# A change to a kernel

A Trainium2 kernel in raw Bass. Each change is traced through the code before it is run; then its result is given, and at the end why.

## The inputs

From the reference program:

~~~python
kernel_name = 'mk_seq_postln_d2_jaxref_r8_61a16f'
~~~

The reference program's inputs, by name, type and shape:

~~~text
L0_attn_hidden_states: float32 [4, 1024, 128]
L0_attn_Wq: float32 [128, 128]
L0_attn_Wk: float32 [128, 128]
L0_attn_Wv: float32 [128, 128]
L0_attn_conv_q: float32 [128, 4]
L0_attn_conv_k: float32 [128, 4]
L0_attn_conv_v: float32 [128, 4]
L0_attn_Wb: float32 [4, 128]
L0_attn_Wmix: float32 [4, 128]
L0_attn_norm_w: float32 [32]
L0_attn_Wo: float32 [128, 128]
L0_ffn_router_w: float32 [8, 128]
L0_ffn_w1: float32 [8, 256, 128]
L0_ffn_w2: float32 [8, 128, 256]
L1_attn_a_param: float32 [128]
L1_attn_w_in: float32 [8, 16, 16]
L1_attn_w_a: float32 [8, 16, 16]
L1_ffn_w1_w: float32 [512, 128]
L1_ffn_w1_s: float32 [512]
L1_ffn_w2_w: float32 [512, 128]
L1_ffn_w2_s: float32 [512]
L1_ffn_h1_w: float32 [512, 512]
L1_ffn_h1_s: float32 [512]
L1_ffn_h2_w: float32 [512, 512]
L1_ffn_h2_s: float32 [512]
L1_ffn_w3_w: float32 [128, 512]
L1_ffn_w3_s: float32 [128]
~~~

## The kernel

This version passes the check below. Parts that the changes do not touch are left out, as marked.

~~~python
from contextlib import ExitStack
import numpy as np
import concourse.bass as bass
import concourse.mybir as mybir
from concourse.alu_op_type import AluOpType as ALU
F32 = mybir.dt.float32
F32R = mybir.dt.float32r
U32 = mybir.dt.uint32
ACT = mybir.ActivationFunctionType
AX = mybir.AxisListType
B, L, D = 4, 1024, 128
NH, DK, C = 4, 32, 32
TOK = 128
NT = L // TOK
W = B * TOK
CN = TOK // C
CT = B * CN
NC = NT * CT
TAPS = 4
HALO = TAPS - 1
E, HID = 8, 256
HC = HID // 128
FF = 512
FC = FF // 128
LN_EPS, RMS_EPS, L2_EPS = 1e-5, 1e-5, 1e-6
WF = 2 * FF + 2 * FC * FF + FC * 128
WM = 2 * E * HID
PIECE = 512
NPIECE = (WM + WF) // PIECE
# ... lines 30 to 35 stand in the diff
N_CONST = C_SEL + E
V_S1, V_S2, V_HS1, V_HS2, V_S3, V_NORM, V_AP = 0, 4, 8, 12, 16, 17, 18
V_EPS, V_L2E, N_VEC = 19, 20, 21
def build(nc, io):
    ctx = ExitStack()
    with ctx:
        top = [(nc.sbuf_base + 63) // 64 * 64]
        def cols(shape):
            n = 4
            for d in shape[1:]:
                n *= d
            return (n + 31) // 32 * 32
        def over(name, shape, dt, at):
            return nc.alloc_sbuf_tensor_at(name, shape, dt, offset=at)
        def sb(name, shape, dt=F32):
            at = top[0]
            top[0] += cols(shape)
            return over(name, shape, dt, at)
        def ps(name):
            return ctx.enter_context(nc.psum_tensor(name, [128, 512], F32))
        def sem(name):
            return ctx.enter_context(nc.semaphore(name))
        cst = sb("cst", [128, N_CONST])
        vec = sb("vec", [128, N_VEC])
        ident = cst[:, C_ID:C_ID + 128]
        mean_w = cst[:, C_MEAN:C_MEAN + 128]
        head_w = cst[:, C_HEAD:C_HEAD + 128]
        causal = cst[:, C_CAUSAL:C_CAUSAL + 32]
        eye = cst[:, C_EYE:C_EYE + 32]
        centre_w = sb("centre_w", [128, 128])
        sel = sb("sel", [128, E], F32R)
        s3row = sb("s3row", [128, 128]); wsum = sb("wsum", [128, 24])
        wsm = sb("wsm", [128, 5, 128])
        wr = sb("wr", [128, E])
        beta_tok = sb("beta_tok", [128, NC])
        lg = sb("lg", [128, B, E]); mx = sb("mx", [128, B, 8]); mi = sb("mi", [128, B, 8], U32)
        mf = sb("mf", [128, B, 2]); gw = sb("gw", [128, B, 2]); gt2 = sb("gt2", [128, B, 2, E])
        gate = sb("gate", [128, B, E]); iota = sb("iota", [128, E])
# ... lines 74 to 97 left out
        texp = sb("texp", [128, 2, B, NH, C])
        spread = sb("spread", [128, 8, NH, C])
        sexp = sb("sexp", [128, B, NH, DK])
# ... lines 101 to 116 left out
        i1 = at_wfl
        kkp = over("kkp", [128, 2 * CT, C], F32, at_fa)
        apm02 = over("apm", [128, C, C], F32, at_fa + 4096)
        apms = [apm02, over("apm1", [128, C, C], F32, at_wfl - 4 * WF + 8192), apm02, over("apm3", [128, C, C], F32, at_xth)]
        tpms = [over("tpm", [128, C, C], F32, at_fa + 8192), over("tpm3", [128, C, C], F32, at_xs)]
        ttps = [over("ttp", [128, 2 * CT, C], F32, at_fa + 12288), over("ttp3", [128, 2 * CT, C], F32, at_xth)]
        ws.append(over("ws1", [128, PIECE], F32, temps + 6144))
        bank = [ps(f"bank{i}") for i in range(8)]
        xsh = [xth, over("xth1", [128, B, TOK + HALO], F32R, temps)]
        xsl = [xtl, over("xtl1", [128, B, TOK + HALO], F32R, temps + 2112)]
        pk1, pk2 = (over(n, [128, CT, NPACK, C], F32, at) for n, at in (("pk1", i1), ("pk2", at_fb)))
        pks = [pk, pk1, pk2, pk1] + [pk2] * 4
        kq = [[a1[:, :], a2[:, :]], [over(n, [128, W], F32, at_fb + 12288 + 2048 * i)[:, :] for i, n in enumerate(("k1", "q1"))]]
        squ = [[a3[:, :], a4[:, :]], [hf[:, 0, :], hf[:, 1, :]]]
        btanh = [a5[:, :], yg[:, 0, :]]
        btran = [oT[:, :], yg[:, 1, :]]
        kspread = [[spread[:, :, :, :], texp[:, :, :, :, :].rearrange("p s b h c -> p (s b) h c")],
                   [gb[:, :, :].rearrange("p s (g h c) -> p (s g) h c", h=NH, c=C),
                    over("spread1", [128, 8, NH, C], F32, at_fb + 12288)[:, :, :, :]]]
        O_G, O_U, O_H1, O_H2, O_W3 = 0, FF, 2 * FF, 2 * FF + FC * FF, 2 * FF + 2 * FC * FF
        O_UP, O_DN = 0, E * HID
        NM = WM // PIECE
        def up_or_down(p):
            return (O_DN + p * PIECE) % WM
        def dense_part(p):
            return O_W3 if p == NM else 3072 + (p - NM - 1) * PIECE if p < NM + 5 else (p - NM - 5) * PIECE
        def buf_of(p):
            return ws[PIECE_BUF[p]]
        def loaded(p):
            return S[f"ws_in{PIECE_BUF[p]}"], 16 * (PIECE_BUF[:p].count(PIECE_BUF[p]) + 1)
        CENTRED = tuple(range((WM - O_DN) // PIECE)) + (NM,)
        def part_of(p, moe, ff):
            o = up_or_down(p) if p < NM else dense_part(p)
            return (moe if p < NM else ff)[:, o:o + PIECE]
        def high_of(p):
            return part_of(p, wmh, wfh)
        def low_of(p):
            return part_of(p, wml, wfl)
# ... lines 155 to 161 stand in the diff
            mixl_done mix_act mix_o o_ready osq_done oss_done ors_done og_done wo_done x1_hi
            r_done lg_ready tk1 tk2 tk3 tk4 tk5 th_done tk6 tk7 gate_ready gtp_done gt_hi gt_ready
            gbp_done gb_ready up_done gelu_done hi1 lo0 lo1 dn_done yg_ready acc_ready
            lru_proj lru_t lru_a lru_m lru_l lru_mult lru_gx lru_b lru_scan hst_ready x3_hi x3_ready
            g_done u_done g_act glu_f glu_hi fa_ready h1_done h1_act h1_hi fb_ready h2_done h2_act h2_hi f2_ready
            w3_done out_stored""".split()
        S = {n: sem(n) for n in names}
        for n in "1234":
            for k in ("d", "sq", "var", "rs", "x"):
                S[k + n] = sem(f"ln{n}_{k}")
        S["y3"], S["mu3"] = sem("ln3_y"), sem("ln3_mu")
        START = """m2_done wu_ready qp_step os_done s_ready o_copied x1 d2
            dn_done lo0 lo1 gelu_done yg_ready acc_ready gb_ready w3_done gt_ready rs3 d3 lg_ready mix_act
            hst_ready out_stored fa_ready h1_done h2_done fb_ready x4 o_ready rs4 d4 x3_ready
            g_act glu_f""".split()
        CREDIT = {n: 1 for n in START}
        def after(name, n):
            return S[name], n + CREDIT.get(name, 0)
        block = ctx.enter_context(nc.Block())
        V, A, P, G = nc.vector, nc.scalar, nc.tensor, nc.gpsimd
        def rep(ap, axis, n):
            shape = list(ap.shape)
            shape[axis] = n
            return ap.broadcast_to(shape)
        def heads(n):
            return rep(cst[:, C_HEAD:C_HEAD + 128].rearrange("p (o h c) -> p o h c", o=1, h=NH), 1, n)
        def f32(ap):
            return ap.bitcast(F32)
        def by_seq(ap):
            return ap.rearrange("p (b n) -> p b n", b=B)
        LN_EXP, LN, SILU = "natural_log_exp_and_others", "natural_log", "silu_and_others"
        def by_chunk(ap):
            return ap.rearrange("p (c i) -> p c i", c=CT)
        def need(eng, name, n):
            if n > 0:
                eng.wait_ge(S[name], n)
        def slot(t):
            return 1 if t % 2 == 0 or t >= LEAD else 0
# ... lines 200 to 238 left out
        def _(sp):
# ... lines 240 to 253 left out
            def load_xs(t):
                need(sp, "beta_proj", t)
# ... lines 256 to 262 left out
            def store_pack(t):
                c0 = 0
                need(sp, "kt_done", t + 1)
                need(sp, "vt_done", t + 1)
                if t > LEAD:
# ... lines 268 to 270 left out
                    sp.dma_start(io["pack"][:, t * CT:t * CT + c0, :, :], pks[t][:, 0:c0, 1:, :])\
# ... lines 272 to 274 left out
                sp.dma_start(io["pack"][:, t * CT + c0:(t + 1) * CT, :, :], pks[t][:, c0:, 1:, :])\
# ... lines 276 to 323 left out
            def dense(m, a, f, inv=0):
                if isinstance(m, int) and m == 0:
# ... lines 326 to 331 left out
            def tails(f, m, a, l, inv=0):
                if a is not None and (not isinstance(a, int) or a < NT - 1):
                    if isinstance(a, int) and a == 3:
# ... lines 335 to 341 left out
        def _(pe):
# ... lines 343 to 345 left out
                mm(out, wh, xl, start=start, stop=False)
                mm(out, wl, xh, start=False, stop=False)
                return mm(out, wh, xh, start=False, stop=stop)
            def flat(ap):
                return ap.rearrange("p h c -> p (h c)")
            def beta(t):
                pe.wait_ge(S["xs_in"], 16 * t + 16)
                if t < LEAD:
                    need(pe, "bt_ready", t)
                elif t != LEAD + 1:
                    need(pe, "gram_read", 2 * t)
                    if t == NT - 1:
                        pe.wait_ge(*after("gb_ready", E))
                mm(by_seq(bank[beta_bank(t)][:, :]), wsm[:, 0, :], xs[:, :, HALO:HALO + TOK]).then_inc(S["beta_proj"], 1)
            def project(t, m):
                pe.wait_ge(S["xt_ready"], t + 1)
                if t < LEAD:
                    need(pe, "qkv_act", 3 * (t - 1) + m + 1)
                elif m < 2:
                    need(pe, "rs_ln", 2 * (t - 1) + m + 1)
                    if t == NT - 1:
                        pe.wait_ge(*after("gelu_done", 3 * E))
                elif t != LEAD + 1:
                    need(pe, "gram_read", 2 * (t - 1) + 1)
                    if t == NT - 1:
                        pe.wait_ge(*after("yg_ready", E))
                o = project_bank(t, m)
                xh, xl = xsh[x_slot(t)], xsl[x_slot(t)]
                for k in range(TAPS):
                    i = mm3(by_seq(bank[o][:, :]), wtaph[:, m, k, :], wtapl[:, m, k, :],
                            xh[:, :, k:k + TOK], xl[:, :, k:k + TOK], start=k == 0, stop=k == TAPS - 1)
                i.then_inc(S["qkv_proj"], 1)
            def squares(t):
                for m in range(2):
                    pe.wait_ge(S["sq_done"], 2 * t + m + 1)
                    if t > 1:
                        need(pe, "rs_ln", 2 * (t - 1) + m + 1)
# ... lines 383 to 389 stand in the diff
                if t >= LEAD and t != LEAD + 1:
                    pe.wait_ge(*((S["bt_ready"], t + 1) if g else (S["qkv_act"], 3 * t + 3)))
                for c in range(8):
                    i = mm(bank[6 + g][:, c * 64:(c + 1) * 64], flat(kspread[slot(t)][g][:, c, :, :]),
                           flat(pks[t][:, g * 8 + c, SK:SQ + 1, :]))
                i.then_inc(S["gram_done"], 1)
            pe.wait_ge(S["w_in"], 32)
            pe.wait_ge(S["wtap_done"], 1)
            beta(0)
            for m in range(3):
                project(0, m)
            pe.wait_ge(S["cst_in"], 16)
            mm(bank[6][:, 0:D], vec[:, V_S3:V_S3 + 1].broadcast_to([128, 128]), ident).then_inc(S["s3_row"], 1)
            pe.wait_ge(S["s3_read"], 1)
            squares(0)
            beta(1)
            project(1, 0)
            project(1, 1)
            squares(1)
            project(1, 2)
            beta(2)
            project(2, 0)
            gram(0, 0)
            gram(0, 1)
            project(2, 1)
            gram(1, 0)
            gram(1, 1)
            project(2, 2)
            for t in range(2, LEAD):
                squares(t)
                if t + 1 < LEAD:
                    beta(t + 1)
                    for m in range(3):
                        project(t + 1, m)
                gram(t, 0)
                gram(t, 1)
            pe.wait_ge(S["s_zero"], 1)
            pe.wait_ge(S["fw_in"], 32)
            pe.wait_ge(S["qkv_act"], 3 * LEAD)
# ... lines 429 to 568 left out
            def dense(m, a, f, inv=0):
                if a is not None:
                    pe.wait_ge(*after("lg_ready", a))
                    if isinstance(m, int) and m == 0:
                        pe.wait_ge(S["qkv_act"], 3 * (LEAD + 2))
                        pe.wait_ge(S["bt_ready"], LEAD + 2)
                    delta_wu(a, 0)
                if isinstance(m, int) and m in (0, 1):
                    pe.wait_ge(S["ws_lo"], WM // PIECE)
                    pe.wait_ge(S["rs_ln"], 2 * (LEAD + 2 + m))
                for e in range(E):
                    if m is not None:
                        up(m, e)
                        if isinstance(m, int) and m in (0, 1) and e == 0:
# ... lines 583 to 627 left out
            def tails(f, m, a, l, inv=0):
                if f is not None:
                    last = f + 2 if m is not None else NT
                    if isinstance(f, int) and f == 0:
# ... lines 632 to 686 left out
        def _(act):
# ... lines 688 to 691 left out
            def heads_in(t, m):
                s, p = slot(t), last_in(slot, t)
                act.wait_ge(S["qkv_proj"], 3 * t + m + 1)
# ... lines 695 to 698 left out
                if m < 2:
                    need(act, "kq_done", 2 * p + 2)
                    need(act, "gram_done", 2 * p + 2)
                    A.activation(kq[s][m], bk[:, :], ACT.Silu).then_inc(S["qkv_act"], 1)
                    act.wait_ge(S["qkv_act"], 3 * t + m + 1)
                    A.activation(squ[s][m], kq[s][m], ACT.Square).then_inc(S["sq_done"], 1)
                else:
                    need(act, "pk_stored", 16 * last_in(pack_slot, t))
                    A.activation(pks[t][:, :, SV, :], by_chunk(bk[:, :]), ACT.Silu).then_inc(S["qkv_act"], 1)
            def beta_in(t):
                act.wait_ge(S["beta_proj"], t + 1)
                need(act, "beta_tmp", last_in(slot, t) + 1)
                if t == NT - 1:
                    act.wait_ge(*after("d2", 1))
                A.activation(btanh[slot(t)], bank[beta_bank(t)][:, :], ACT.Tanh, scale=0.5).then_inc(S["bt_ready"], 1)
            def norms_ln(t):
                s = slot(t)
                for m in range(2):
                    act.wait_ge(S["ss_done"], 2 * t + m + 1)
                    A.activation(squ[s][m], bank[squares_bank(t) + m][:, :], ACT.Ln, bias=l2e).then_inc(S["rs_ln"], 1)
            def norms_exp(t):
                s = slot(t)
                for m in range(2):
                    act.wait_ge(S["rs_ln"], 2 * t + m + 1)
                    A.activation(squ[s][m], squ[s][m], ACT.Exp, scale=-0.5).then_inc(S["rs_act"], 1)
            def key_spread(t, g):
                s, p = slot(t), last_in(slot, t)
                act.wait_ge(S["kq_done"], 2 * t + 1 + g)
                need(act, "gram_done", 2 * p + g + 1)
                for h in range(NH):
                    i = A.activation(kspread[s][g][:, :, h, :], pks[t][:, g * 8:(g + 1) * 8, SK, :], ACT.Copy,
                                     scale=head_w[:, h * DK:h * DK + 1])
                i.then_inc(S["kexp_done"], 1)
            act.wait_ge(S["w_in"], 32)
            for m in range(3):
                heads_in(0, m)
            beta_in(0)
            heads_in(1, 0)
            heads_in(1, 1)
            beta_in(1)
            A.preload_act_table_set(LN_EXP)
            norms_ln(0)
            norms_ln(1)
            norms_exp(0)
            norms_exp(1)
# ... lines 744 to 752 stand in the diff
                    heads_in(t, m)
                beta_in(t)
                A.preload_act_table_set(LN_EXP)
                norms_ln(t)
                norms_exp(t)
                key_spread(t, 0)
                key_spread(t, 1)
            def square(n, t, src, dst):
                act.wait_ge(*after("d" + n, t + 1))
                A.activation(dst[:, :], src[:, :], ACT.Square).then_inc(S["sq" + n], 1)
            def rstd_ln(n, t, bk, dst):
                act.wait_ge(S["var" + n], t + 1)
                A.activation(dst[:, :], bank[bk][:, :], ACT.Ln, bias=eps).then_inc(S["rs" + n], 1)
            def rstd_exp(n, t, dst):
                act.wait_ge(*after("rs" + n, 2 * t + 1) if n in "34" else (S["rs" + n], 2 * t + 1))
                A.activation(dst[:, :], dst[:, :], ACT.Exp, scale=-0.5).then_inc(S["rs" + n], 1)
            def mix_tanh(a):
                act.wait_ge(S["mixl_done"], a + 1)
                act.wait_ge(*after("x1", a))
                A.activation(a4[:, :], bank[3][:, :], ACT.Tanh, scale=0.5).then_inc(S["mix_act"], 1)
            def head_squares(a):
                act.wait_ge(*after("o_ready", a + 1))
                A.activation(a2[:, :], a1[:, :], ACT.Square).then_inc(S["osq_done"], 1)
            def head_ln(a):
                act.wait_ge(S["oss_done"], a + 1)
                A.activation(a5[:, :], bank[2][:, :], ACT.Ln, scale=1.0 / DK, bias=eps).then_inc(S["ors_done"], 1)
            def head_exp(a):
                act.wait_ge(S["ors_done"], 2 * a + 1)
                A.activation(a5[:, :], a5[:, :], ACT.Exp, scale=-0.5).then_inc(S["ors_done"], 1)
            def attention_square(a):
                act.wait_ge(S["wo_done"], a + 1)
                A.activation(a2[:, :], bank[3][:, :], ACT.Square).then_inc(S["sq1"], 1)
            def lru_tanh(m):
                act.wait_ge(S["x2"], m + 1)
                act.wait_ge(S["lru_proj"], 2 * m + 1)
                A.activation(m1[:, :], bank[0][:, :], ACT.Tanh, scale=0.5).then_inc(S["lru_t"], 1)
# ... lines 789 to 794 stand in the diff
                A.activation(m3[:, :], m2[:, :], ACT.Exp, scale=spv[:, 10:11], bias=spv[:, 10:11])\
                    .then_inc(S["lru_a"], 1)
            def lru_root(m):
                act.wait_ge(S["lru_m"], m + 1)
                A.activation(m4[:, :], m4[:, :], ACT.Ln, scale=-1.0).then_inc(S["lru_l"], 1)
                act.wait_ge(S["lru_l"], m + 1)
                A.activation(m4[:, :], m4[:, :], ACT.Exp, scale=0.5).then_inc(S["lru_mult"], 1)
            def gate_tanh(a):
                act.wait_ge(S["tk3"], a + 1)
                A.activation(gw[:, :, 0], gw[:, :, 1], ACT.Tanh, scale=0.5).then_inc(S["th_done"], 1)
            def ramp1(a, s):
                for c in range(3):
                    heads_in(s, c)
                beta_in(s)
                A.preload_act_table_set(LN_EXP)
                norms_ln(s)
                norms_exp(s)
                key_spread(s, 0)
                key_spread(s, 1)
                mix_tanh(a)
                heads_in(s + 1, 0)
                beta_in(s + 1)
            def ramp2(a, s):
                head_squares(a)
                heads_in(s, 1)
                A.preload_act_table_set(LN_EXP)
                head_ln(a)
                head_exp(a)
                norms_ln(s)
                norms_exp(s)
                attention_square(a)
                key_spread(s, 0)
                rstd_ln("1", a, 2, a4)
                rstd_exp("1", a, a4)
                A.preload_act_table_set(SILU)
                heads_in(s, 2)
                key_spread(s, 1)
                gate_tanh(a)
            def ramp3(m, a, s):
# ... lines 834 to 851 left out
                key_spread(s, 0)
                key_spread(s, 1)
# ... lines 854 to 860 left out
            def dense(m, a, f, inv=0):
                for e in range(E):
                    if m is not None:
# ... lines 864 to 871 left out
                        if e == 0 and isinstance(m, int) and m in (0, 1):
                            act.wait_ge(S["gram_done"], 2 * (LEAD + 2 + m))
                        if e == 1 and isinstance(m, int) and m in (0, 1):
# ... lines 875 to 961 left out
                if A_:
                    gate_tanh(a)
                if M_:
                    A.preload_act_table_set(LN_EXP)
                    rstd_ln("3", m, 1, m3)
                    rstd_exp("3", m, m3)
                if F_:
                    gelu2(f, 2)
                    gelu2(f, 3)
            schedule(act, (ramp1, ramp2, ramp3), dense, tails)
        @block.gpsimd
        def _(pool):
            for name, n in CREDIT.items():
                pool.sem_inc(S[name], n)
            pool.wait_ge(S["cst_in"], 16)
            def solve(p, rows):
                apm, tpm = apms[p], tpms[p // 3]
                for j in rows:
                    n, k, done = C - 1 - j, j + 1, (C - 1) * p + j
                    if j == 0:
                        pool.wait_ge(S["inv_in"], p + 1)
                        pool.wait_ge(S["tinit"], 2 * p + 2)
                    need(pool, "t_step", done)
                    m = tmp[:, 0:n * k].rearrange("p (i k) -> p i k", i=n)
                    a = rep(apm[:, j, j + 1:C].rearrange("p (i o) -> p i o", o=1), 2, k)
                    r = rep(tpm[:, j:j + 1, 0:k], 1, n)
                    G.tensor_tensor(m, a, r, ALU.mult).then_inc(S["t_mul"], 1)
                    pool.wait_ge(S["t_mul"], done + 1)
                    o = tpm[:, j + 1:C, 0:k]
                    G.tensor_tensor(o, o, m, ALU.subtract).then_inc(S["t_step"], 1)
            def solve_init(p):
                tpm = tpms[p // 3]
                if p == 3:
                    pool.wait_ge(S["ws_lo"], NPIECE)
                    pool.wait_ge(S["qkv_proj"], 3 * NT)
                else:
                    need(pool, "t_turned", p)
                G.memset(tpm[:, :, :], 0.0).then_inc(S["tinit"], 1)
# ... lines 1000 to 1005 stand in the diff
                    pool.wait_ge(S["gram_done"], 2 * LEAD - 2)
                    pool.wait_ge(S["t_ready"], 1)
                    src = ttps[0][:, 0:CT, :].rearrange("p (b n) c -> p b n c", b=B)
                else:
                    pool.wait_ge(S["tb_in"], 16 * a)
                    src = tb
                pool.wait_ge(*after("m2_done", CN * a + max(n - 1, 0)))
                G.tensor_tensor(texp[:, n % 2, :, :, :], rep(src[:, :, n:n + 1, :], 2, NH), heads(B), ALU.mult)\
                    .then_inc(S["texp_ready"], 1)
            def ramp1(a, s):
                t_spread(a, 0)
                t_spread(a, 1)
                solve_init(1)
                solve(1, range(5))
                t_spread(a, 2)
                solve(1, range(5, 11))
                t_spread(a, 3)
                solve(1, range(11, C - 1))
            def ramp2(a, s):
                t_spread(a + 1, 0)
                t_spread(a + 1, 1)
                solve_init(2)
                solve(2, range(10))
            def ramp3(m, a, s):
                t_spread(a + 1, 0)
                t_spread(a + 1, 1)
                solve(2, range(17, C - 1))
            def dense(m, a, f, inv=0):
                for e in range(E):
                    if m is not None:
                        k = E * m + e
                        pool.wait_ge(S["hi1"], k + 1)
                        sh, sl = high_slot(e) + 1, low_slot(e) + 1
                        G.tensor_tensor(fbl[:, sl, :], hf[:, 1, :], f32(fbh[:, sh, :]), ALU.subtract)\
                            .then_inc(S["lo1"], 1)
                        if e:
                            pool.wait_ge(*after("yg_ready", k))
                            if e == 1:
# ... lines 1044 to 1046 left out
                            G.tensor_tensor(acc[:, :], (x1 if e == 1 else acc)[:, :], yg[:, (e - 1) % 2, :], ALU.add)\
# ... lines 1048 to 1052 left out
                    if isinstance(m, int) and m == 0 and e < E - 1:
# ... lines 1054 to 1060 left out
            def tails(f, m, a, l, inv=0):
                if f is not None:
                    for c in range(FC):
                        pool.wait_ge(S["glu_hi"], FC * f + c + 1)
                        G.tensor_tensor(fal[:, c, :], hf[:, c % 2, :], f32(fah[:, c, :]), ALU.subtract)\
                            .then_inc(S["fa_ready"], 1)
                    for o in range(FC):
                        pool.wait_ge(S["h1_hi"], FC * f + o + 1)
                        G.tensor_tensor(fbl[:, o, :], hf[:, o % 2, :], f32(fbh[:, o, :]), ALU.subtract)\
                            .then_inc(S["fb_ready"], 1)
                if a is not None and (not isinstance(a, int) or a < NT - 1):
                    t_spread(a + 1, 0)
                    t_spread(a + 1, 1)
                if f is not None:
                    for o in range(FC):
                        pool.wait_ge(S["h2_hi"], FC * f + o + 1)
                        G.tensor_tensor(fal[:, o, :], hf[:, o % 2, :], f32(fah[:, o, :]), ALU.subtract)\
# ... lines 1078 to 1084 left out
        def _(dve):
            tt, ts, stt = V.tensor_tensor, V.tensor_scalar, V.scalar_tensor_tensor
            dve.wait_ge(S["conv_in"], 32)
            tt(wtap[:, :, :, :], rep(wqkv[:, :, :].rearrange("p m (o n) -> p m o n", o=1), 2, TAPS),
               conv[:, :, :, :], ALU.mult).then_inc(S["wtap_f"], 1)
            dve.wait_ge(S["wtap_hi"], 1)
            tt(wtapl[:, :, :, :], wtap[:, :, :, :], f32(wtaph[:, :, :, :]), ALU.subtract).then_inc(S["wtap_done"], 1)
            def split_x(t):
                x = x_slot(t)
                dve.wait_ge(S["xs_in"], 16 * t + 16)
                need(dve, "qkv_proj", 3 * last_in(x_slot, t) + 3)
# ... lines 1096 to 1098 left out
            def unit_rows(t):
                s = slot(t)
                pack = pks[t]
                need(dve, "pk_stored", 16 * last_in(pack_slot, t))
                for m in range(2):
                    dve.wait_ge(S["rs_act"], 2 * t + m + 1)
                    tt(pack[:, :, SK + m, :], by_chunk(kq[s][m]), by_chunk(squ[s][m]), ALU.mult).then_inc(S["kq_done"], 1)
                dve.wait_ge(S["kq_done"], 2 * t + 1)
                V.transpose(pack[:, :, SKT, :], pack[:, :, SK, :]).then_inc(S["kt_done"], 1)
            def value_rows(t):
                pack = pks[t]
                dve.wait_ge(S["qkv_act"], 3 * t + 3)
                V.transpose(pack[:, :, SVT, :], pack[:, :, SV, :]).then_inc(S["vt_done"], 1)
            def beta_rows(t):
                s = slot(t)
# ... lines 1114 to 1116 left out
                ts(beta_tok[:, t * CT:(t + 1) * CT], btran[s][:, 0:W:C], 0.5, 0.5, ALU.mult, ALU.add)\
                    .then_inc(S["beta_tok_done"], 1)
            def gram_rows(t, g):
                pack = pks[t]
                bk = bank[6 + g][:, :].rearrange("p (c s i) -> p c s i", c=8, s=2)
                dve.wait_ge(S["gram_done"], 2 * t + g + 1)
# ... lines 1123 to 1125 left out
                tt(pack[:, g * 8:(g + 1) * 8, SATT, :], bk[:, :, 1, :],
                   rep(causal.rearrange("p (o i) -> p o i", o=1), 1, 8), ALU.mult)
                tt(kkp[:, c0:c0 + 8, :], bk[:, :, 0, :],
                   rep(beta_tok[:, t * CT + g * 8:t * CT + g * 8 + 8].rearrange("p (c o) -> p c o", o=1), 2, C),
                   ALU.mult).then_inc(S["gram_read"], 1)
# ... lines 1131 to 1135 left out
            def solve_out(p):
# ... lines 1137 to 1143 left out
                tt(ttp[:, :, :], ttp[:, :, :],
                   rep(beta_tok[:, 2 * p * CT:2 * (p + 1) * CT].rearrange("p (c o) -> p c o", o=1), 2, C), ALU.mult)\
                    .then_inc(S["t_ready"], 1)
            def centre_rows(w, total, name, count):
                V.tensor_reduce(total, w, AX.X, ALU.add).then_inc(S[name + "_sum"], 1)
                dve.wait_ge(S[name + "_sum"], count)
                ts(total, total, -1.0 / D, None, ALU.mult).then_inc(S[name + "_mean"], 1)
                dve.wait_ge(S[name + "_mean"], count)
                tt(w, w, rep(total.rearrange("p (g o) -> p g o", o=1), 2, D), ALU.add).then_inc(S[name + "_cen"], 1)
            def split_pieces(pieces):
                for p in pieces:
                    dve.wait_ge(*loaded(p))
                    if p in CENTRED:
                        w = buf_of(p)[:, :].rearrange("p (g o) -> p g o", o=D)
                        if p == NM:
                            tt(w, w, rep(s3row[:, :].rearrange("p (g o) -> p g o", g=1), 1, FC), ALU.mult)\
# ... lines 1160 to 1169 left out
            def sp_op(i):
                i.then_inc(S["sp_step"], 1)
                n_sp[0] += 1
                dve.wait_ge(S["sp_step"], n_sp[0])
            col = lambda k: spv[:, k:k + 1]
            def softplus_log():
                n_sp[0] = 2
                dve.wait_ge(S["sp_step"], 2)
                sp_op(ts(col(2), col(1), 2.0, None, ALU.add))
                sp_op(V.reciprocal(col(3), col(2)))
                sp_op(tt(col(4), col(1), col(3), ALU.mult))
                sp_op(tt(col(5), col(4), col(4), ALU.mult))
                sp_op(ts(col(6), col(5), 1.0 / 17, 1.0 / 15, ALU.mult, ALU.add))
                for k in (13, 11, 9, 7, 5, 3, 1):
                    sp_op(tt(col(7), col(6), col(5), ALU.mult))
                    sp_op(ts(col(6), col(7), 1.0 / k, None, ALU.add))
                sp_op(tt(col(7), col(6), col(4), ALU.mult))
                sp_op(ts(col(8), ap, 0.0, None, ALU.max))
                sp_op(stt(col(9), col(7), 2.0, col(8), ALU.mult, ALU.add))
                sp_op(ts(col(10), col(9), -4.0, None, ALU.mult))
                sp_op(ts(col(11), col(9), -8.0, None, ALU.mult))
            split_x(0)
            dve.wait_ge(S["w_in"], 32)
            stt(col(0), ap, -1.0, ap, ALU.mult, ALU.max).then_inc(S["sp_step"], 1)
            dve.wait_ge(S["cst_in"], 16)
            V.tensor_copy(sel[:, :], cst[:, C_SEL:C_SEL + E])
            tt(centre_w[:, :], ident, mean_w, ALU.subtract).then_inc(S["cen_ready"], 1)
            V.memset(f32(gtT[:, :]), 0.0)
            V.memset(sexp[:, :, :, :], 0.0)
            V.memset(hst[:, :], 0.0).then_inc(S["s_zero"], 1)
            dve.wait_ge(S["s3_row"], 1)
            V.tensor_copy(s3row[:, :], bank[6][:, 0:D]).then_inc(S["s3_read"], 1)
            split_x(1)
            centre_rows(wsm[:, 2:3, :], wsum[:, 20:21], "wo", 1)
            beta_rows(0)
            value_rows(0)
            split_x(2)
            split_pieces(PIECES[0][:1])
            beta_rows(1)
            unit_rows(0)
            unit_rows(1)
            split_pieces(PIECES[0][1:2])
            gram_rows(0, 0)
            gram_rows(0, 1)
            gram_rows(1, 0)
            gram_rows(1, 1)
            solve_in(0)
            value_rows(1)
            split_x(3)
            split_pieces(PIECES[1][:2])
            for t in range(2, LEAD):
                unit_rows(t)
                if t == LEAD - 1:
                    split_pieces(PIECES[t - 1][2:])
                    solve_in(1)
                value_rows(t)
                if t + 2 <= LEAD:
                    split_x(t + 2)
                beta_rows(t)
                split_pieces(PIECES[t][:2])
                gram_rows(t, 0)
                gram_rows(t, 1)
# ... lines 1232 to 1238 stand in the diff
            def scale(n, t, buf, rs, out):
                dve.wait_ge(*after("rs" + n, 2 * t + 2) if n in "34" else (S["rs" + n], 2 * t + 2))
                return tt(out[:, :], buf[:, :], rs[:, :], ALU.mult)
            def delta_spread(t, n):
                k = CN * t + n
                dve.wait_ge(*after("m2_done", k + 1))
                dve.wait_ge(*after("os_done", k))
                tt(spread[:, :, :, :], rep(bank[0][:, 0:256].rearrange("p (s o c) -> p s o c", s=8, o=1), 2, NH),
                   heads(8), ALU.mult).then_inc(S["wu_ready"], 1)
            def delta_qp(t, n):
                k = CN * t + n
                dve.wait_ge(S["m4_done"], k + 1)
                bk = bank[1][:, 0:256].rearrange("p (b s c) -> p b s c", b=B, s=2)
                tt(qpc[:, :, 0, :], pk[:, n:CT:CN, SQ, :], bk[:, :, 0, :], ALU.subtract).then_inc(S["qp_step"], 1)
                tt(qpc[:, :, 1, :], rep(eye.rearrange("p (o c) -> p o c", o=1), 1, B), bk[:, :, 1, :],
                   ALU.subtract).then_inc(S["qp_step"], 1)
            def delta_out(t, n):
                k = CN * t + n
                dve.wait_ge(*after("os_done", k + 1))
                ob = bank[2][:, 0:256].rearrange("p (b s c) -> p b s c", b=B, s=2)
                for h in range(NH):
                    i = V.transpose(sexp[32 * h:32 * h + 32, :, h, :], ob[32 * h:32 * h + 32, :, 1, :])
                i.then_inc(S["s_ready"], 1)
                V.tensor_copy(oT[:, :].rearrange("p (b n c) -> p b n c", b=B, n=CN)[:, :, n, :], ob[:, :, 0, :])\
                    .then_inc(S["o_copied"], 1)
            def gated(m, e):
                k = E * m + e
                dve.wait_ge(*after("dn_done", k + 1))
                dve.wait_ge(*after("gb_ready", k + 1))
                dve.wait_ge(*after("acc_ready", (E - 1) * m + max(e - 1, 0)))
                tt(yg[:, e % 2, :], bank[6][:, :], gb[:, e % 2, :], ALU.mult).then_inc(S["yg_ready"], 1)
            def mix(a):
                vT = pk[:, :, SV, :]
                dve.wait_ge(*after("o_copied", CN * a + CN))
                tt(by_chunk(a3[:, :]), by_chunk(oT[:, :]), vT, ALU.subtract).then_inc(S["mix_o"], 1)
                dve.wait_ge(*after("mix_act", a + 1))
                dve.wait_ge(S["mix_o"], 2 * a + 1)
                stt(a3[:, :], a4[:, :], 1.0, a3[:, :], ALU.add, ALU.mult).then_inc(S["mix_o"], 1)
            def mix_end(a):
                dve.wait_ge(S["mix_o"], 2 * a + 2)
                stt(by_chunk(a1[:, :]), by_chunk(a3[:, :]), 0.5, pk[:, :, SV, :], ALU.mult, ALU.add)\
                    .then_inc(S["o_ready"], 1)
            def head_scale(a):
                dve.wait_ge(S["ors_done"], 2 * a + 2)
                stt(a3[:, :], a1[:, :], vec[:, V_NORM:V_NORM + 1], a5[:, :], ALU.mult, ALU.mult)\
                    .then_inc(S["og_done"], 1)
            def lru_input(m):
                dve.wait_ge(S["lru_t"], 2 * m + 1)
                stt(m1[:, :], m1[:, :], 1.0, x2[:, :], ALU.add, ALU.mult).then_inc(S["lru_gx"], 1)
                dve.wait_ge(S["lru_a"], 2 * m + 1)
                ts(m4[:, :], m4[:, :], 1.0, -1e-19, ALU.subtract, ALU.min).then_inc(S["lru_m"], 1)
            def lru_scan(m):
                dve.wait_ge(S["lru_mult"], m + 1)
                dve.wait_ge(S["lru_gx"], m + 1)
                stt(m1[:, :], m1[:, :], 0.5, m4[:, :], ALU.mult, ALU.mult).then_inc(S["lru_b"], 1)
                dve.wait_ge(S["lru_b"], m + 1)
                dve.wait_ge(*after("hst_ready", m))
                for b in range(B):
                    c = slice(b * TOK, (b + 1) * TOK)
                    i = V.tensor_tensor_scan(m2[:, c], m3[:, c], m1[:, c], hst[:, b:b + 1], ALU.mult, ALU.add)
# ... lines 1299 to 1309 left out
            def top_two(a):
# ... lines 1311 to 1326 left out
                for s in range(2):
                    i = tt(gt2[:, :, s, :], rep(iota[:, :].rearrange("p (o e) -> p o e", o=1), 1, B),
                           rep(mf[:, :, s:s + 1], 2, E), ALU.is_equal)
                i.then_inc(S["tk5"], 1)
            def gate_weights(a):
                dve.wait_ge(S["th_done"], a + 1)
                ts(gw[:, :, 1], gw[:, :, 0], -0.5, 0.5, ALU.mult, ALU.add).then_inc(S["tk6"], 1)
                dve.wait_ge(S["tk6"], 2 * a + 1)
                ts(gw[:, :, 0], gw[:, :, 0], 0.5, 0.5, ALU.mult, ALU.add).then_inc(S["tk6"], 1)
                dve.wait_ge(S["tk6"], 2 * a + 2)
                dve.wait_ge(S["tk5"], a + 1)
                for s in range(2):
                    i = tt(gt2[:, :, s, :], gt2[:, :, s, :], rep(gw[:, :, s:s + 1], 2, E), ALU.mult)
# ... lines 1340 to 1347 left out
            def ramp1(a, s):
                delta_spread(a, 0)
                split_pieces(PIECES[s])
                delta_qp(a, 0)
                delta_out(a, 0)
                delta_spread(a, 1)
                delta_qp(a, 1)
                split_x(s + 1)
                delta_out(a, 1)
                delta_spread(a, 2)
                delta_qp(a, 2)
                unit_rows(s)
                delta_out(a, 2)
                delta_spread(a, 3)
                value_rows(s)
                beta_rows(s)
                delta_qp(a, 3)
                gram_rows(s, 0)
                delta_out(a, 3)
                mix(a)
                mix_end(a)
                gram_rows(s, 1)
            def ramp2(a, s):
                solve_in(2)
                split_pieces(PIECES[s][:2])
                head_scale(a)
                unit_rows(s)
                beta_rows(s)
                solve_out(1)
                attention_norm(a)
                top_two(a)
                value_rows(s)
                gram_rows(s, 0)
                gate_weights(a)
                gram_rows(s, 1)
                gate_rows(a)
                split_pieces(PIECES[s][2:])
                split_x(s + 1)
# ... lines 1386 to 1391 stand in the diff
                unit_rows(s)
                top_two(a)
                centre("3", m, m1, 0)
                gate_weights(a)
                value_rows(s)
                beta_rows(s)
                gram_rows(s, 0)
                gate_rows(a)
                gram_rows(s, 1)
            def dense(m, a, f, inv=0):
                if a is not None:
                    delta_spread(a, 0)
                for e in range(E):
                    if isinstance(m, int) and m == 0 and e in (2, 4, 6):
                        split_pieces(PIECES[NT - 1][e // 2 - 1:e // 2])
                    if inv == 1 and e == 2:
                        solve_out(2)
                        solve_in(3)
                    if m is not None:
                        k = E * m + e
                        sh, sl = high_slot(e), low_slot(e)
                        dve.wait_ge(*after("gelu_done", 3 * k + 2))
                        dve.wait_ge(*after("dn_done", E * m + max(e - 1, 0)))
                        if e == 0 and isinstance(m, int) and m in (0, 1):
                            dve.wait_ge(S["pk_half"], 16 * (m + 1))
                        tt(fbl[:, sl, :], hf[:, 0, :], f32(fbh[:, sh, :]), ALU.subtract).then_inc(S["lo0"], 1)
                        dve.wait_ge(*after("gelu_done", 3 * k + 3))
                        V.tensor_copy(fbh[:, sh + 1, :], hf[:, 1, :]).then_inc(S["hi1"], 1)
                    if m is not None and e == E - 1:
                        gated(m, e - 1)
                    if a is not None:
                        (delta_out if e % 2 else delta_qp)(a, e // 2)
                    if e == 0 and f is not None:
                        dve.wait_ge(*after("w3_done", f + 1))
                        dve.wait_ge(*after("out_stored", 16 * f))
                        tt(f1[:, :], bank[6][:, :], x3[:, :], ALU.add).then_inc(S["d4"], 1)
                    if e == 0:
                        x = m - 1 if m is not None else f + 1 if f is not None else NT
                        if not isinstance(x, int) or 0 <= x < NT:
# ... lines 1431 to 1453 left out
            def tails(f, m, a, l, inv=0):
                F_, M_, A_, L_ = f is not None, m is not None, a is not None, l is not None
                def glu(c):
# ... lines 1457 to 1459 left out
                    if c == 0 and isinstance(f, int) and f == 0:
# ... lines 1461 to 1464 left out
                    stt(hf[:, c % 2, :], bank[5 + 2 * (c % 2)][:, :], vec[:, V_S2 + c:V_S2 + c + 1],
                        gb[:, c % 2, :], ALU.mult, ALU.mult).then_inc(S["glu_f"], 1)
# ... lines 1467 to 1511 left out
def _layout(a):
    f = lambda n: np.asarray(a[n], dtype=np.float32)
    T = lambda m: np.ascontiguousarray(m.T)
# ... lines 1515 to 1520 left out
    rep = lambda m: np.repeat(m, DK, axis=0).T
# ... lines 1522 to 1527 left out
    wsm = np.stack([rep(f("L0_attn_Wb")), rep(f("L0_attn_Wmix")), f("L0_attn_Wo").T,
# ... lines 1529 to 1545 left out
    vec[:, V_NORM] = np.tile(f("L0_attn_norm_w"), NH)
# ... lines 1547 to 1572 left out
~~~

## The check

Each version is built for the chip and then run in the instruction-level simulator with its race detector on. The run must end, and the outputs must be finite and agree with the reference within bounds. A version can fail by a data race, a semaphore race, a deadlock, NaN or inf, wrong values, a read of memory that it has not written, or a refusal by the build. The simulator fills memory that was never written with NaN and refuses most reads of bytes that still belong to an earlier tile.

## Change 1, to the kernel above

~~~diff
--- before.py
+++ after.py
@@ -30,6 +30,7 @@
 PIECES = ((0, 1), (2, 3), (4, 5), (6, 7, 8), (9, 10, 11), (12,), (13, 14, 15), (16, 17, 18))
 PIECE_BUF = tuple(p % 2 for p in range(NPIECE))
 LEAD = 5
+SP_STEPS = 26
 SK, SQ, SV, SATT, SKT, SVT = range(6)
 NPACK = 6
 C_ID, C_MEAN, C_HEAD, C_CAUSAL, C_EYE, C_SEL = 0, 128, 256, 384, 416, 448
@@ -155,7 +156,7 @@
         names = """w_in cst_in conv_in x_in pk_half pk_stored pk_loaded tb_in fw_in ws_in0 ws_in1 ws_hi ws_lo xs_in tt_stored
             ws_sum ws_mean ws_cen s3_row s3_read cen_ready w3_scaled wo_sum wo_mean wo_cen
             wtap_f wtap_hi wtap_done xt_hi xt_ready
-            beta_proj qkv_proj qkv_act sq_done ss_done rs_ln rs_act kq_done kt_done vt_done kexp_done gram_done
+            beta_proj qkv_proj qkv_act sq_done ss_done rs_ln rs_act kq_done kt_done vt_done kexp_done kexp_pool gram_done
             bt_ready beta_tmp beta_tok_done gram_read
             inv_in tinit t_mul t_step t_turned t_ready s_zero sp_step
             texp_ready m2_done wu_ready m4_done qp_step os_done s_ready o_copied
@@ -383,7 +384,10 @@
                     mm(bank[squares_bank(t) + m][:, :], head_w, squ[slot(t)][m]).then_inc(S["ss_done"], 1)
             def gram(t, g):
                 pe.wait_ge(S["kq_done"], 2 * t + 2)
-                pe.wait_ge(S["kexp_done"], 2 * t + g + 1)
+                if t < 2:
+                    pe.wait_ge(S["kexp_pool" if g else "kexp_done"], t + 1)
+                else:
+                    pe.wait_ge(S["kexp_done"], 2 * t + g - 1)
                 need(pe, "gram_read", 2 * (t - 1) + g + 1)
                 if t == 0:
                     pe.wait_ge(S["rs_ln"], 4)
@@ -744,9 +748,7 @@
             act.wait_ge(S["sp_step"], 1)
             A.activation(spv[:, 1:2], spv[:, 0:1], ACT.Exp, scale=-1.0).then_inc(S["sp_step"], 1)
             key_spread(0, 0)
-            key_spread(0, 1)
             key_spread(1, 0)
-            key_spread(1, 1)
             heads_in(1, 2)
             for t in range(2, LEAD):
                 for m in range(3):
@@ -789,6 +791,8 @@
                 act.wait_ge(S["lru_proj"], 2 * m + 2)
                 A.activation(m2[:, :], bank[1][:, :], ACT.Tanh, scale=0.5).then_inc(S["lru_t"], 1)
             def lru_decay(m):
+                if isinstance(m, int) and m == 0:
+                    act.wait_ge(S["sp_step"], SP_STEPS)
                 act.wait_ge(S["lru_t"], 2 * m + 2)
                 A.activation(m4[:, :], m2[:, :], ACT.Exp, scale=spv[:, 11:12], bias=spv[:, 11:12])\
                     .then_inc(S["lru_a"], 1)
@@ -1000,6 +1004,10 @@
                 pool.wait_ge(S["tinit"], 2 * p + 1)
                 G.memset(tpm[:, :, :].rearrange("p i k -> p (i k)")[:, 0:C * C:C + 1], 1.0).then_inc(S["tinit"], 1)
             solve_init(0)
+            for t in range(2):
+                pool.wait_ge(S["kq_done"], 2 * t + 2)
+                G.tensor_tensor(kspread[slot(t)][1], rep(pks[t][:, 8:16, SK:SK + 1, :], 2, NH), heads(8), ALU.mult)\
+                    .then_inc(S["kexp_pool"], 1)
             solve(0, range(C - 1))
             def t_spread(a, n):
                 if isinstance(a, int) and a == 0:
@@ -1232,7 +1240,6 @@
                 if t < LEAD - 2 or t == LEAD - 1:
                     split_pieces(PIECES[t][2:])
             solve_out(0)
-            softplus_log()
             def centre(n, t, buf, bk):
                 dve.wait_ge(S["mu" + n], t + 1)
                 tt(buf[:, :], buf[:, :], bank[bk][:, :], ALU.subtract).then_inc(S["d" + n], 1)
@@ -1386,6 +1393,7 @@
             def ramp3(m, a, s):
                 head_scale(a)
                 scale("2", m, m1, m3, x2).then_inc(S["x2"], 1)
+                softplus_log()
                 lru_input(m)
                 attention_norm(a)
                 lru_scan(m)
~~~

### Trace

1. The diff in order.
 - `SP_STEPS = 26` is a new constant.
 - A semaphore `kexp_pool` is added.
 - PE `gram(t, g)`: for t < 2 it waits `kexp_pool` (g=1) or `kexp_done` (g=0) at t+1; otherwise it waits `kexp_done` at 2t+g-1.
 - ACT loses `key_spread(0, 1)` and `key_spread(1, 1)`.
 - ACT `lru_decay` waits `sp_step` at 26 when m is 0.
 - Pool writes `kspread[slot(t)][1]` for t = 0, 1, between `solve_init(0)` and `solve(0, ...)`.
 - DVE moves `softplus_log()` from after `solve_out(0)` into `ramp3`, after the x2 scale.

2. Counts of `kexp_done`. ACT now gives 1 after `key_spread(0, 0)`, 2 after `key_spread(1, 0)`, 3 and 4 for t=2, 5 and 6 for t=3, and 13 and 14 for t=7. PE asks t=0,g=0: 1; t=1,g=0: 2; t=2: 3 and 4; t=7: 14+0-1=13 and 14. Each matches. `kexp_pool` gets 1 and 2 from Pool alone; PE asks 1 and 2. Both semaphores have a single incrementing engine, so no other increment can satisfy a wait. Any use of `kexp_done` in the omitted lines cannot be judged; no printed line outside `gram` waits on it.

3. Operands of the new Pool op. `pks[t][:, 8:16, SK:SK + 1, :]` is [128,8,1,32], and `rep` on axis 2 gives [128,8,4,32]. `heads(8)` is [128,1,4,32] widened to [128,8,4,32]. Output for t=0: slot 1, `spread1`, [128,8,4,32]. Output for t=1: slot 0, `texp` viewed as `p (s b) h c`, [128,8,4,32]. All are fp32 in SBUF, which GpSimd may reach; no PSUM operand appears. The pattern is that of `t_spread`.

4. Are the values the same? The removed code scaled head h by column `head_w[:, h*DK]`; the new one multiplies by every column of head h. `head_w` also serves as the matrix that sums squares within a head, and `heads(...)` already serves as the head mask in `delta_spread`. With a block mask the columns within one head are equal, so the product agrees. Its loading is covered: Pool waits `cst_in` 16 at its start.

5. Who else touches `spread1`? It begins at at_fb+12288 and takes 8*4*32*4 = 4096 bytes, exactly the bytes of `k1` and `q1` (2048 each). So for t=0 Pool overwrites slot 1's `kq`. Readers of those bytes are ACT's Square and DVE's `unit_rows(0)`. Pool waits `kq_done` 2, which comes after both products of `unit_rows(0)`. Those waited `rs_act` 1 and 2, which followed `rs_ln`, `ss_done` and `sq_done`, so the Squares have finished. The overlap closes on the reading side.

6. And the next writers? `heads_in(2, 0)` writes `k1` with p = 0: it waits `kq_done` 2 and `gram_done` 2. `gram_done` 2 is raised by `gram(0, 1)`, which waited `kexp_pool` 1. So the Pool write and the PE read both precede it. `key_spread(2, 1)` waits `gram_done` 2 as well.

7. `texp` for t=1. Pool waits `kq_done` 4, and `gram(1, 1)` waits `kexp_pool` 2. The next writer, `key_spread(3, 1)`, has p=1 and waits `gram_done` 4, given by `gram(1, 1)`. Pool's own later `t_spread(0, ...)` waits `gram_done` 8, given by `gram(3, 1)`. The Trainium skill's GPSIMD page warns that successive Pool instructions do not order the cores against each other; here the two new ops write different buffers and read DVE data, and `solve` touches neither buffer.

8. Is the source `pks[1]` safe from reuse? `pks[1]` and `pks[3]` are both `pk1`. `unit_rows(3)` waits `pk_stored` for the earlier user, and the store includes `SATT`, which `gram_rows(1, 1)` writes only after `gram_done` 4, hence after Pool's read. The store's own `gram_read` wait lies in omitted lines, but storing `SATT` needs it in the old version too. `pks[0]` is `pk`, whose next writer is not in the lead: t=2 uses `pk2`.

9. What left ACT with the two removed calls? Waits on `kq_done` 2 and 4 went. The following `key_spread(1, 0)` waits `kq_done` 3, and `heads_in(1, 2)` writes only `SV`. The t=2 calls wait `kq_done` 2 themselves, the t=3 calls `kq_done` 4. No later ACT write leaned on the removed waits alone.

10. Could Pool and DVE block each other? Pool reaches the new waits after `solve_init(0)`, which waits only for its own `tinit`. DVE runs `unit_rows(0)` and `unit_rows(1)` before `gram_rows(0, 0)` and `solve_in(0)`; ACT's `norms_exp(1)` needs nothing from Pool. Then PE gets `kexp_pool` 1 and DVE gets `gram_done` 2. `solve(0, ...)` starts later, merely a delay. No cycle.

11. Count of `softplus_log`. It starts at 2. Four ops up to `col(5)` give 6, `ts(col(6)...)` gives 7, seven pairs give 21, and `col(7)`, `col(8)`, `col(9)`, `col(10)`, `col(11)` give 22 to 26. So 26 is the exact last value and covers both columns that `lru_decay` reads.

12. Does moving it starve a reader or form a cycle? The order seems to be `ramp1(0, 5)`, `ramp2(0, 6)`, `dense(0, 1, ...)`, `ramp3(0, 1, 7)`: Pool's rows 10 to 16 of `solve(2, ...)` fit the seven trips e < E-1 of `dense` with m == 0, between `range(10)` in `ramp2` and `range(17, ...)` in `ramp3`. The schedule lines themselves are omitted. Thus `ramp3` has m=0 and holds the first LRU. DVE issues x2, softplus, then `lru_input`; softplus waits only `sp_step` 2, raised long before by ACT, and its own steps. ACT in `lru_tanh` waits x2, then `lru_decay` waits 26. `lru_input` waits `lru_t` and `lru_a` afterwards. No loop forms.

13. Is `sp_step` ambiguous? DVE gives 1, ACT waits 1 and gives 2, DVE waits 2 before each further step. `col(1)` sits in the same `spv` tile as columns 10 and 11, which live on, and `ap` is a column of `vec`. For m ≥ 1 ACT has already passed the wait.

14. Semaphore total: about 147 names with the ln ones, under the 256 the Trainium skill states for a core, of which some are reserved. No SBUF is added.

15. Weighing. The riskiest new access is Pool's write of `spread1` over `k1`/`q1`; `pool.wait_ge(S["kq_done"], 2 * t + 2)` closes it before, and the `gram_done` 2 wait in `heads_in(2, 0)` after. The remaining doubt is in omitted lines that might use `kexp_done` or `spv`. The expectation is a pass.

Verdict before the run: it passes the check (chance of passing: 88 in 100).

### Result

The version passed the check. It also gave the right result on a Trainium2 chip.

## Why change 1 passed

A near version failed with a data race:

~~~text
RaceCondition: Single-core race (core 0)
WRITE(spread1_133) without proper synchronization with prior op READ(q1_132) which is DVE instruction #30, but this WRITE is only synchronized with DVE instructions through #29.
Prior Instruction I-6484 : DVE TensorTensor wait:S[rs_act]>=2 out=[dt.float32@pk_93_set+32:[[3072, 128], [192, 16], [1, 32]]] in=[dt.float32@q1_132_set:[[512, 128], [1, 512]], dt.float32@hf_79_set+512:[[1024, 128], [1, 512]]] op=AluOpType.mult  update:S[kq_done]++1
[cut]
~~~

From that version to this one:

~~~diff
--- before.py
+++ after.py
@@ -31,4 +31,5 @@
 PIECE_BUF = tuple(p % 2 for p in range(NPIECE))
 LEAD = 5
+SP_STEPS = 26
 SK, SQ, SV, SATT, SKT, SVT = range(6)
 NPACK = 6
@@ -791,4 +792,6 @@
                 A.activation(m2[:, :], bank[1][:, :], ACT.Tanh, scale=0.5).then_inc(S["lru_t"], 1)
             def lru_decay(m):
+                if isinstance(m, int) and m == 0:
+                    act.wait_ge(S["sp_step"], SP_STEPS)
                 act.wait_ge(S["lru_t"], 2 * m + 2)
                 A.activation(m4[:, :], m2[:, :], ACT.Exp, scale=spv[:, 11:12], bias=spv[:, 11:12])\
@@ -1003,5 +1006,5 @@
             solve_init(0)
             for t in range(2):
-                pool.wait_ge(S["kq_done"], 2 * t + 1)
+                pool.wait_ge(S["kq_done"], 2 * t + 2)
                 G.tensor_tensor(kspread[slot(t)][1], rep(pks[t][:, 8:16, SK:SK + 1, :], 2, NH), heads(8), ALU.mult)\
                     .then_inc(S["kexp_pool"], 1)
~~~

The riskiest spot is Pool's first spread. `slot(0)` is 1, so for t=0 the output is `spread1`: 4096 bytes at `at_fb + 12288`, exactly `k1` (2048) followed by `q1` (2048). `unit_rows(0)` reads `k1` and then `q1`, each product raising `kq_done` once. The data Pool needs, the `SK` rows, is complete at `kq_done` 1, but its destination is free only at 2. `pool.wait_ge(S["kq_done"], 2 * t + 2)` asks for 2, so both reads are done.

The near version waited `2 * t + 1`, that is 1. Its message names the `spread1_133` write against the read of `q1_132` by I-6484, the product that raises the second `kq_done`, with Pool synchronized only through DVE #29 while the read is #30. The rule comes from the code's overlay and the message: a write over aliased bytes must be ordered after all their earlier readers, not only after its own input; here that takes the wait for the last reader. On a chip the engines run independently, so that race could have spoiled the q product; the near version's chip result is not run.

On the far side, `heads_in(2, 0)` rewrites `k1` only after `gram_done` 2, raised by `gram(0, 1)`, which waits `kexp_pool` 1. The near version also lacked the `SP_STEPS` wait; its run stopped at this race and shows nothing about that.

The trace in hindsight. The forecast was right. Step 5 decided it: it found the 4096-byte overlap and the wait at 2; step 6 closed the next writer. Recounted: `kexp_done` ends at 2 + 12 = 14, `softplus_log` ends at 26, and the semaphores number 125 + 20 + 2 = 147. Step 7's "`solve` touches neither buffer" rests on the address of `tmp`, which is left out. Step 8 leans partly on a left-out store wait, though DVE issues `unit_rows(3)` after `gram_rows(1, 1)`, which waits `gram_done` 4. Step 12's order is inferred from Pool's row ranges, and step 4's block form of `head_w` from its uses. The pass settles the values and the absence of a deadlock for this program.

To carry over. When a producer moves to another engine and its output overlays other tensors, check that its wait covers the last reader of every overlaid tensor, not just the readiness of its input; here one count of `kq_done` separates the two.
